# A change to a kernel

A Trainium2 kernel in raw Bass. Each change is traced through the code before it is run; then its result is given, and at the end why.

## The inputs

The reference program's inputs, by name, type and shape:

~~~text
L0_attn_a_x: float32 [8, 512, 1024]
L0_attn_a_wq_w: float32 [1024, 1024]
L0_attn_a_wq_b: float32 [1024]
L0_attn_a_wk_w: float32 [32, 1024]
L0_attn_a_wk_b: float32 [32]
L0_attn_a_wv_w: float32 [32, 1024]
L0_attn_a_wv_b: float32 [32]
L0_attn_a_wo_w: float32 [1024, 1024]
L0_attn_a_wo_b: float32 [1024]
L0_attn_b_w_down: float32 [128, 1024]
L0_attn_b_b_down: float32 [128]
L0_attn_b_w_up: float32 [1024, 128]
L0_attn_b_b_up: float32 [1024]
L0_attn_b_gate1: float32 []
L0_attn_b_hy_in_w: float32 [552, 128]
L0_attn_b_hy_conv_w: float32 [288, 1, 7]
L0_attn_b_hy_conv_b: float32 [288]
L0_attn_b_hy_dt_bias: float32 [4]
L0_attn_b_hy_A_log: float32 [4]
L0_attn_b_hy_D: float32 [4]
L0_attn_b_hy_fcD_w: float32 [4, 256]
L0_attn_b_hy_norm_w: float32 [256]
L0_attn_b_hy_out_w: float32 [128, 256]
L0_ffn_W_base: float32 [1024, 1024]
L0_ffn_b_base: float32 [1024]
L0_ffn_enc0: float32 [32, 1024]
L0_ffn_enc1: float32 [8, 1024]
L0_ffn_coefs0: float32 [3, 1024, 32]
L0_ffn_coefs1: float32 [3, 1024, 8]
L0_ffn_mask0: bool [3, 1024, 32]
L0_ffn_mask1: bool [3, 1024, 8]
~~~

## The kernel

This version passes the check below. Parts that the changes do not touch are left out, as marked.

~~~python
from contextlib import ExitStack
import concourse.bass as bass
from concourse import mybir
P = 128
EPS = 1e-5
ALU = mybir.AluOpType
ACT = mybir.ActivationFunctionType
AX = mybir.AxisListType
F32 = mybir.dt.float32
F32R = mybir.dt.float32r
BF16 = mybir.dt.bfloat16
U8 = mybir.dt.uint8
def attention_program(nc, x, wq_t, wkv_t, wo_t, bq, bkv, kv_scale, bo, ident, ident_b, causal_b, wq_split, x1):
    BATCH, T, D = x.shape
    HEAD = wkv_t.shape[1] // 4
    TILES, CH = T // P, D // P
    GROUPS, GH = D // P, P // HEAD
    HALF = 512
    KROWS = 3 * HEAD
    NG = BATCH * GROUPS
    S_UNITS = [(3, (0,)), (3, (1,)), (3, (2,)), (3, (3,)), (2, (0,)), (2, (1,)), (2, (2,)), (2, (3,)), (1, (0, 1)), (1, (2, 3)),
               (0, (0, 1, 2, 3))]
    T_UNITS = [(0, (0,)), (0, (1,)), (0, (2,)), (0, (3,)), (1, (0,)), (1, (1,)), (1, (2,)), (1, (3,)), (2, (0, 1)), (2, (2, 3)),
               (3, (0, 1, 2, 3))]
    U, FIRST_B = len(S_UNITS), 4
    S0, ST0, PROJ, AV, DEN, MISC = 0, 2, 4, 5, 6, 7
    Y_TILES = 2 * TILES
    DMA = 16
    STACK = 3 * GH * DMA
    with ExitStack() as ctx:
        def sb(name, shape, dt=F32):
            return ctx.enter_context(nc.sbuf_tensor(name, shape, dt))
        def sem(name):
            return ctx.enter_context(nc.semaphore(name))
        wo_hi, wo_lo = sb("wo_hi", [P, CH, D], F32R), sb("wo_lo", [P, CH, D], F32R)
        wkv_hi, wkv_lo = sb("wkv_hi", [P, CH, P], F32R), sb("wkv_lo", [P, CH, P], F32R)
        wq_hi, wq_lo = sb("wq_hi", [P, CH, P], F32R), sb("wq_lo", [P, CH, P], F32R)
        xr = sb("xr", [P, 2, D])
        xn_hi, xn_lo = sb("xn_hi", [P, CH, T], F32R), sb("xn_lo", [P, CH, T], F32R)
        at_hi, at_lo = sb("at_hi", [P, CH, T], F32R), sb("at_lo", [P, CH, T], F32R)
        q_hi, q_lo = sb("q_hi", [P, T], F32R), sb("q_lo", [P, T], F32R)
        q_stack = sb("q_stack", [KROWS + 1, 2, GH, T], F32R)
        k_stack = sb("k_stack", [KROWS + 1, 2, T], F32R)
        v_sb = sb("v_sb", [P, 2, TILES, HEAD])
        ones = sb("ones", [P, HEAD])
        pt = [sb(f"pt_{k}", [P, GH, T - k * P]) for k in range(TILES)]
        top = sb("top", [P, P])
        top_rows = sb("top_rows", [GH * TILES, P], F32R)
        att = sb("att", [P, T])
        stats, mean_var = sb("stats", [P, 2, 2, 6]), sb("mean_var", [P, 2, 2])
        var_eps, inv_std, neg_half = sb("var_eps", [P, 2]), sb("inv_std", [P, 2]), sb("neg_half", [P, 1])
        bo_rows = sb("bo_rows", [P, D])
        bq_sb, bkv_sb, kvs_sb, bkv_scaled = sb("bq_sb", [P, CH]), sb("bkv_sb", [P, 1]), sb("kvs_sb", [P, 1]), sb("bkv_scaled", [P, 1])
        ident_r, causal_r = sb("ident_r", [P, P], F32R), sb("causal_r", [P, P], F32R)
        identb_sb, causal_sb = sb("identb_sb", [P, P], BF16), sb("causal_sb", [P, P], BF16)
        ps = ctx.enter_context(nc.psum_tensor("ps_attn", [P, 8, HALF], F32))
        ident_f = ident_r[:, :].bitcast(F32)
        params_in, stage_in, staged_hi, staged_lo = (sem("params_in"), [sem("stage_in_0"), sem("stage_in_1")], sem("staged_hi"),
                                                     sem("staged_lo"))
        wq_out, setup_done, shift_done, bkv_ready, mask_done = (sem("wq_out"), sem("setup_done"), sem("shift_done"), sem("bkv_ready"),
                                                               sem("mask_done"))
        def wq_chunk(a, b, c):
            return (a if c < CH // 2 else b)[:, 2 * (c % (CH // 2)):2 * (c % (CH // 2)) + 2, :].rearrange("p a m -> p (a m)")
        staged = [(wkv_t.rearrange("(c p) m -> p c m", p=P), wkv_hi[:, :, :], wkv_lo[:, :, :])]
        staged += [(wq_t[c * P:(c + 1) * P, :], wq_chunk(at_hi, at_lo, c), wq_chunk(xn_hi, xn_lo, c)) for c in range(CH)]
        staged += [(wo_t[c * P:(c + 1) * P, :], wo_hi[:, c, :], wo_lo[:, c, :]) for c in range(CH)]
        def stage(n):
            s = xr[:, n % 2, :]
            return s.rearrange("p (c m) -> p c m", c=CH) if n == 0 else s
        with nc.Block() as block:
            @block.sync
            def _(sp):
                for n, (src, _, _) in enumerate(staged):
                    if n >= 2:
                        sp.wait_ge(staged_lo, n - 1)
                    sp.dma_start(stage(n), src).then_inc(stage_in[n % 2], DMA)
                    if 0 <= n - 3 < CH:
                        for part, w in enumerate(staged[n - 2][1:]):
                            sp.dma_start(wq_split[part, :, :, n - 3, :].rearrange("g p m -> p g m"),
                                         w.bitcast(F32).rearrange("p (g m) -> p g m", g=GROUPS)).then_inc(wq_out, DMA)
                sp.wait_ge(wq_out, 2 * CH * DMA)
            @block.gpsimd
            def _(pool):
                nc.gpsimd.memset(neg_half[:, :], -0.5).then_inc(setup_done, 1)
                nc.gpsimd.memset(ones[:, :], 1.0).then_inc(setup_done, 1)
                nc.gpsimd.memset(top[:, :], 0.0).then_inc(setup_done, 1)
                pool.wait_ge(params_in, 6 * DMA)
                nc.gpsimd.tensor_tensor(bkv_scaled[:, :], bkv_sb[:, :], kvs_sb[:, :], ALU.mult).then_inc(bkv_ready, 1)
                pool.wait_ge(setup_done, 3)
            @block.scalar
            def _(act):
                params = [(identb_sb[:, :], ident_b), (causal_sb[:, :], causal_b),
                          (bo_rows[:, :], bo), (bq_sb[:, :], bq), (bkv_sb[:, :], bkv), (kvs_sb[:, :], kv_scale)]
                for dst, src in params:
                    act.dma_start(dst, src).then_inc(params_in, DMA)
                for n, (_, hi, _) in enumerate(staged):
                    act.wait_ge(stage_in[n % 2], DMA * (n // 2 + 1))
                    nc.scalar.copy(hi, stage(n)).then_inc(staged_hi, 1)
                act.wait_ge(bkv_ready, 1)
                act.wait_ge(params_in, 6 * DMA)
            @block.vector
            def _(dve):
                dve.wait_ge(params_in, 6 * DMA)
                nc.vector.memset(k_stack[KROWS:KROWS + 1, :, :].bitcast(F32), -1.0).then_inc(shift_done, 1)
                nc.vector.tensor_copy(ident_r[:, :], identb_sb[:, :]).then_inc(mask_done, 1)
                nc.vector.tensor_copy(causal_r[:, :], causal_sb[:, :]).then_inc(mask_done, 1)
                for n, (_, hi, lo) in enumerate(staged):
                    dve.wait_ge(staged_hi, n + 1)
                    nc.vector.tensor_tensor(lo, stage(n), hi.bitcast(F32), ALU.subtract).then_inc(staged_lo, 1)
                dve.wait_ge(setup_done, 3)
            @block.tensor
            def _(pe):
                pe.wait_ge(mask_done, 2)
                pe.wait_ge(setup_done, 3)
                pe.wait_ge(shift_done, 1)
                pe.wait_ge(staged_lo, len(staged))
        xr_in = [sem("xr_in_0"), sem("xr_in_1")]
        stats_done, mv_done, eps_done, std_done, xn_done = (sem("stats_done"), sem("mv_done"), sem("eps_done"), sem("std_done"),
                                                            sem("xn_done"))
        xt_ready, xhi_done, xlo_done = sem("xt_ready"), sem("xhi_done"), sem("xlo_done")
        kv_ready, kv_done, khi_done, k_done, vt_ready, v_done = (sem("kv_ready"), sem("kv_done"), sem("khi_done"), sem("k_done"),
                                                                 sem("vt_ready"), sem("v_done"))
        wq_in, q_ready, qhi_done, qlo_done, qs_in = sem("wq_in"), sem("q_ready"), sem("qhi_done"), sem("qlo_done"), sem("qs_in")
        s_ready, s_used, top_done, topt_ready, top_rows_done, top_in = (sem("s_ready"), sem("s_used"), sem("top_done"),
                                                                        sem("topt_ready"), sem("top_rows_done"), sem("top_in"))
        st_ready, exp_done, sel_done, a_done, b_done = (sem("st_ready"), sem("exp_done"), sem("sel_done"), sem("a_done"),
                                                        sem("b_done"))
        inv_done, att_done, ohi_done, olo_done = sem("inv_done"), sem("att_done"), sem("ohi_done"), sem("olo_done")
        r_bias, y_ready, y_added, x1_out = sem("r_bias"), sem("y_ready"), sem("y_added"), [sem("x1_out_0"), sem("x1_out_1")]
        def x_load(b, t):
            return (t if b == 0 else TILES * (2 * b - 1) + t) // 2 + 1
        def r_load(b, t):
            return (TILES * 2 * (b + 1) + t if b + 1 < BATCH else TILES * (2 * BATCH - 1) + t) // 2 + 1
        def stored(b, t):
            return 2 * b + t // 2 + 1
        def next_row(M):
            return (M + 2) // GROUPS if (M + 2) % GROUPS == 0 and M + 2 < NG else None
        def last_row(M):
            return M // GROUPS - 1 if M % GROUPS == 0 and M else None
        STEPS = range(-2, NG + 1)
        def inside(G):
            return 0 <= G < NG
        with nc.Block(no_gpsimd_drain=True) as block:
            @block.sync
            def _(sp):
# ... lines 146 to 153 left out
                def load_r(b, t):
                    if t >= 2:
                        sp.wait_ge(x1_out[t % 2], stored(b, t - 2) * DMA)
                    elif b + 1 < BATCH:
                        sp.wait_ge(xt_ready, 2 * (TILES * (b + 1) + t + 3))
                    else:
                        sp.wait_ge(x1_out[t % 2], stored(b - 1, t + 2) * DMA)
                    sp.dma_start(xr[:, t % 2, :], x[b, t * P:(t + 1) * P, :]).then_inc(xr_in[t % 2], DMA)
# ... lines 162 to 164 left out
                def load_wq(G):
                    if G:
                        sp.wait_ge(q_ready, G)
                    for part, w in ((0, wq_hi), (1, wq_lo)):
                        sp.dma_start(w[:, :, :].bitcast(F32), wq_split[part, G % GROUPS]).then_inc(wq_in, DMA)
                def stack(G):
                    sp.wait_ge(qhi_done, G + 1)
                    if G >= 2:
                        sp.wait_ge(st_ready, U * (G - 1))
                    for place, src in ((0, q_hi), (2, q_hi), (1, q_lo)):
                        if place == 1:
                            sp.wait_ge(qlo_done, G + 1)
                        for j in range(GH):
                            sp.dma_start(q_stack[place * HEAD:(place + 1) * HEAD, G % 2, j, :].bitcast(F32),
                                         src[j * HEAD:(j + 1) * HEAD, :].bitcast(F32)).then_inc(qs_in, DMA)
                def shift(G):
                    sp.wait_ge(top_rows_done, G + 1)
                    sp.dma_start(q_stack[KROWS:KROWS + 1, G % 2, :, :].bitcast(F32).rearrange("o j (i t) -> o (j i) t", t=P),
                                 top_rows[:, :].bitcast(F32)).then_inc(top_in, DMA)
                load_x(0, 0)
                load_x(0, 1)
                load_wq(0)
                for M in STEPS:
                    if inside(M):
                        shift(M)
                    if (b := next_row(M)) is not None:
                        load_x(b, 2)
                        load_x(b, 3)
                    if inside(M + 3):
                        load_wq(M + 3)
                    if M % GROUPS == 4 and inside(M + GROUPS):
                        load_x(M // GROUPS + 1, 0)
                        load_x(M // GROUPS + 1, 1)
                    if inside(M + 2):
                        stack(M + 2)
                    if M % GROUPS == GROUPS - 1 and inside(M):
                        load_r(M // GROUPS, 0)
                        load_r(M // GROUPS, 1)
# ... lines 203 to 212 left out
            def _(pool):
                def inv_sqrt(b, t):
                    n = TILES * b + t
                    pool.wait_ge(mv_done, n + 1)
                    nc.gpsimd.tensor_scalar(var_eps[:, t % 2:t % 2 + 1], mean_var[:, t % 2, 1:2], EPS, None, ALU.add).then_inc(eps_done, 1)
                    pool.wait_ge(eps_done, n + 1)
                    nc.gpsimd.tensor_tensor(inv_std[:, t % 2:t % 2 + 1], var_eps[:, t % 2:t % 2 + 1], neg_half[:, :],
                                            ALU.pow).then_inc(std_done, 1)
                def cut(G, k):
                    pool.wait_ge(exp_done, U * G + (4, 8, 10, 11)[k])
                    diagonal = pt[k][:, :, 0:P]
                    nc.gpsimd.affine_select(diagonal, diagonal, [[0, GH], [1, P]], ALU.is_ge, 0.0, base=0,
                                            channel_multiplier=-1).then_inc(sel_done, 1)
                def finish_low(G):
                    pool.wait_ge(ohi_done, G + 1)
                    c = G % GROUPS
                    nc.gpsimd.tensor_tensor(at_lo[:, c, :], att[:, :], at_hi[:, c, :].bitcast(F32), ALU.subtract).then_inc(olo_done, 1)
                def add_bias(b, t):
                    pool.wait_ge(xr_in[t % 2], r_load(b, t) * DMA)
                    nc.gpsimd.tensor_tensor(xr[:, t % 2, :], xr[:, t % 2, :], bo_rows[:, :], ALU.add).then_inc(r_bias, 1)
                for M in STEPS:
                    if M == -2:
                        inv_sqrt(0, 0)
                        inv_sqrt(0, 1)
                    if inside(M - 1):
                        for k in range(1, TILES):
                            cut(M - 1, k)
                    if inside(M):
                        cut(M, 0)
                    if inside(M - 1):
                        finish_low(M - 1)
                    if (b := next_row(M)) is not None:
                        inv_sqrt(b, 2)
                        inv_sqrt(b, 3)
                    if M % GROUPS == 5 and inside(M + GROUPS):
                        inv_sqrt(M // GROUPS + 1, 0)
                        inv_sqrt(M // GROUPS + 1, 1)
                    if (b := last_row(M)) is not None:
                        for t in range(TILES):
                            add_bias(b, t)
            @block.scalar
            def _(act):
                def x_high(b, t):
                    for h, bank in enumerate((PROJ, MISC)):
                        act.wait_ge(xt_ready, 2 * (TILES * b + t) + h + 1)
                        nc.scalar.copy(xn_hi[:, 4 * h:4 * h + 4, t * P:(t + 1) * P],
                                       ps[:, bank, :].rearrange("p (c t) -> p c t", t=P)).then_inc(xhi_done, 1)
                def copy_rows(G):
                    act.wait_ge(topt_ready, G + 1)
                    if G:
                        act.wait_ge(top_in, G * DMA)
                    nc.scalar.copy(top_rows[:, :], ps[0:GH * TILES, MISC, 0:P]).then_inc(top_rows_done, 1)
                def exps(G, units):
                    for u in units:
                        k, heads = T_UNITS[u]
                        n = U * G + u
                        act.wait_ge(st_ready, n + 1)
                        if u == 0 and G:
                            act.wait_ge(a_done, G)
                        if u == FIRST_B and G:
                            act.wait_ge(b_done, G)
                        width = T - k * P
                        nc.scalar.activation(pt[k][:, heads[0]:heads[0] + len(heads), :].rearrange("p j t -> p (j t)"),
                                             ps[:, ST0 + n % 2, 0:width * len(heads)], ACT.Exp).then_inc(exp_done, 1)
                def q_high(G):
                    act.wait_ge(q_ready, G + 1)
                    if G:
                        act.wait_ge(qs_in, G * STACK)
                    nc.scalar.activation(q_hi[:, :], ps[:, PROJ, :], ACT.Identity,
                                         bias=bq_sb[:, G % GROUPS:G % GROUPS + 1]).then_inc(qhi_done, 1)
                def finish_high(G):
                    act.wait_ge(att_done, G + 1)
                    if G % GROUPS == 0 and G:
                        act.wait_ge(y_ready, Y_TILES * (G // GROUPS))
                    nc.scalar.copy(at_hi[:, G % GROUPS, :], att[:, :]).then_inc(ohi_done, 1)
                def kv_out(b):
                    act.wait_ge(kv_ready, b + 1)
                    if b:
                        act.wait_ge(olo_done, GROUPS * b - 2)
                    nc.scalar.activation(att[:, :], ps[:, MISC, :], ACT.Identity, bias=bkv_scaled[:, :],
                                         scale=kvs_sb[:, :]).then_inc(kv_done, 1)
                for M in STEPS:
                    b = next_row(M)
                    if inside(M):
                        copy_rows(M)
                    if b is not None:
                        x_high(b, 0)
                    if inside(M):
                        exps(M, (0, 1))
                    if b is not None:
                        x_high(b, 1)
                    if inside(M):
                        exps(M, (2, 3))
                    if inside(M - 1):
                        finish_high(M - 1)
                    if inside(M):
                        exps(M, (4, 5))
                    if b is not None:
                        x_high(b, 2)
                    elif inside(M + 2):
                        q_high(M + 2)
                    if inside(M):
                        exps(M, (6, 7, 8, 9, 10))
                    if b is not None:
                        x_high(b, 3)
                        kv_out(b)
                        q_high(M + 2)
            @block.vector
            def _(dve):
                def moments(b, t):
                    n = TILES * b + t
                    dve.wait_ge(xr_in[t % 2], x_load(b, t) * DMA)
                    for h in range(2):
                        nc.vector.bn_stats(stats[:, t % 2, h, :], xr[:, t % 2, h * HALF:(h + 1) * HALF]).then_inc(stats_done, 1)
                    dve.wait_ge(stats_done, 2 * (n + 1))
                    nc.vector.bn_aggr(mean_var[:, t % 2, :], stats[:, t % 2, :, :]).then_inc(mv_done, 1)
                def normalise(b, t):
                    n = TILES * b + t
                    dve.wait_ge(mv_done, n + 1)
                    dve.wait_ge(std_done, n + 1)
                    nc.vector.tensor_scalar(xr[:, t % 2, :], xr[:, t % 2, :], mean_var[:, t % 2, 0:1], inv_std[:, t % 2:t % 2 + 1],
                                            ALU.subtract, ALU.mult).then_inc(xn_done, 1)
                def x_low(b, t):
                    for h, bank in enumerate((PROJ, MISC)):
                        dve.wait_ge(xhi_done, 2 * (TILES * b + t) + h + 1)
                        cols = (slice(None), slice(4 * h, 4 * h + 4), slice(t * P, (t + 1) * P))
                        nc.vector.tensor_tensor(xn_lo[cols], ps[:, bank, :].rearrange("p (c t) -> p c t", t=P),
                                                xn_hi[cols].bitcast(F32), ALU.subtract).then_inc(xlo_done, 1)
                def tops(G, units):
                    for u in units:
                        i, heads = S_UNITS[u]
                        n = U * G + u
                        width = (i + 1) * P
                        dve.wait_ge(s_ready, n + 1)
                        if u == 0 and G:
                            dve.wait_ge(topt_ready, G)
                        out = top[:, 0:GH * TILES].rearrange("p (j i) -> p j i", i=TILES)[:, heads[0]:heads[0] + len(heads), i]
                        nc.vector.tensor_reduce(out, ps[:, S0 + n % 2, 0:width * len(heads)].rearrange("p (j k) -> p j k", k=width),
                                                      AX.X, ALU.max).then_inc(s_used, 1)
                def divide(G):
                    dve.wait_ge(b_done, G + 1)
                    if G:
                        dve.wait_ge(olo_done, G)
                    nc.vector.reciprocal(att[:, :], ps[:, DEN, :]).then_inc(inv_done, 1)
                    dve.wait_ge(inv_done, G + 1)
                    nc.vector.tensor_tensor(att[:, :], ps[:, AV, :], att[:, :], ALU.mult).then_inc(att_done, 1)
                def q_low(G):
                    dve.wait_ge(qhi_done, G + 1)
                    if G:
                        dve.wait_ge(qs_in, G * STACK)
                    nc.vector.scalar_tensor_tensor(q_lo[:, :], ps[:, PROJ, :], bq_sb[:, G % GROUPS:G % GROUPS + 1],
                                                   q_hi[:, :].bitcast(F32), ALU.add, ALU.subtract).then_inc(qlo_done, 1)
                def kv_in(b):
                    dve.wait_ge(kv_done, b + 1)
                    nc.vector.tensor_copy(k_stack[0:KROWS, b % 2, :], att[0:KROWS, :]).then_inc(khi_done, 1)
                    dve.wait_ge(khi_done, b + 1)
                    low = slice(2 * HEAD, 3 * HEAD)
                    nc.vector.tensor_tensor(k_stack[low, b % 2, :], att[low, :], k_stack[low, b % 2, :].bitcast(F32),
                                            ALU.subtract).then_inc(k_done, 1)
                    dve.wait_ge(vt_ready, b + 1)
                    nc.vector.tensor_copy(v_sb[:, b % 2, :, :], ps[:, MISC, 0:TILES * HEAD].rearrange("p (k d) -> p k d", d=HEAD)
                                          ).then_inc(v_done, 1)
                def add_residual(b):
                    for n in range(Y_TILES):
                        t, h = divmod(n, 2)
                        dve.wait_ge(r_bias, TILES * b + t + 1)
                        dve.wait_ge(y_ready, Y_TILES * b + n + 1)
                        half = xr[:, t % 2, h * HALF:(h + 1) * HALF]
                        nc.vector.tensor_tensor(half, ps[:, (MISC, PROJ)[n % 2], :], half, ALU.add).then_inc(y_added, 1)
                for M in STEPS:
                    b = next_row(M)
                    if M == -2:
                        for t in range(2):
                            moments(0, t)
                            normalise(0, t)
                    if b is not None:
                        x_low(b, 0)
                    if inside(M + 1):
                        tops(M + 1, (0, 1))
                    if inside(M - 1):
                        divide(M - 1)
                    if inside(M + 1):
                        tops(M + 1, (2, 3))
                    if b is not None:
                        x_low(b, 1)
                        moments(b, 2)
                    if inside(M + 1):
                        tops(M + 1, (4, 5))
                    if b is not None:
                        normalise(b, 2)
                        moments(b, 3)
                    if inside(M + 1):
                        tops(M + 1, (6, 7))
                    if b is not None:
                        x_low(b, 2)
                        normalise(b, 3)
                    if inside(M + 1):
                        tops(M + 1, (8,))
                    if b is None and inside(M + 2):
                        q_low(M + 2)
                    if inside(M + 1):
                        tops(M + 1, (9, 10))
                    if b is not None:
                        x_low(b, 3)
                        kv_in(b)
                        q_low(M + 2)
                    if M % GROUPS == 5 and inside(M + GROUPS):
                        for t in range(2):
                            moments(M // GROUPS + 1, t)
                            normalise(M // GROUPS + 1, t)
                    if (b := last_row(M)) is not None:
                        add_residual(b)
            @block.tensor
            def _(pe):
                def split_product(out, a_hi, a_lo, b_hi, b_lo, first, last):
                    nc.tensor.matmul(out, a_hi, b_hi, start=first, stop=False)
                    nc.tensor.matmul(out, a_lo, b_hi, start=False, stop=False)
                    return nc.tensor.matmul(out, a_hi, b_lo, start=False, stop=last)
                def q_part(G, chunks):
                    for c in chunks:
                        if c == 0:
                            pe.wait_ge(wq_in, (G + 1) * 2 * DMA)
                            if G % GROUPS:
                                pe.wait_ge(qlo_done, G)
                            if G % GROUPS == 3 and G >= GROUPS:
                                pe.wait_ge(y_added, Y_TILES * (G // GROUPS))
                        mm = split_product(ps[:, PROJ, :], wq_hi[:, c, :], wq_lo[:, c, :], xn_hi[:, c, :], xn_lo[:, c, :],
                                           c == 0, c == CH - 1)
                    if c == CH - 1:
                        mm.then_inc(q_ready, 1)
                def transposes(b, t):
                    n = TILES * b + t
                    pe.wait_ge(xn_done, n + 1)
                    for h, bank in enumerate((PROJ, MISC)):
                        if t:
                            pe.wait_ge(xlo_done, 2 * (n - 1) + h + 1)
                        elif b and h == 0:
                            pe.wait_ge(qlo_done, GROUPS * b)
                        elif b:
                            pe.wait_ge(top_rows_done, GROUPS * b - 1)
                        for c in range(4):
                            mm = nc.tensor.transpose(ps[:, bank, c * P:(c + 1) * P],
                                                     xr[:, t % 2, (4 * h + c) * P:(4 * h + c + 1) * P], ident_f)
                        mm.then_inc(xt_ready, 1)
# ... lines 457 to 468 left out
                def scores(G, u):
                    i, heads = S_UNITS[u]
                    n, b = U * G + u, G // GROUPS
                    width = (i + 1) * P
                    if u == 0:
                        pe.wait_ge(qs_in, (G + 1) * STACK)
                        if G % GROUPS == 0:
                            pe.wait_ge(k_done, b + 1)
                    if n >= 2:
                        pe.wait_ge(s_used, n - 1)
                    bank = ps[:, S0 + n % 2, 0:width * len(heads)]
                    for m, j in enumerate(heads):
                        nc.tensor.matmul(bank[:, m * width:(m + 1) * width], q_stack[0:KROWS, G % 2, j, i * P:(i + 1) * P],
                                         k_stack[0:KROWS, b % 2, 0:width], start=(m == 0), stop=False)
                    diagonal = bank.rearrange("p (j k) -> p j k", k=width)[:, :, i * P:width]
                    nc.tensor.matmul(diagonal, ident_r[:, :], causal_r[:, None, :].to_broadcast([P, len(heads), P]),
                                     start=False, stop=True).then_inc(s_ready, 1)
# ... lines 486 to 513 left out
                def weigh_first(G):
                    pe.wait_ge(sel_done, TILES * G + 1)
                    if G:
                        pe.wait_ge(att_done, G)
                    weigh(G, (0,), a_done)
                def weigh_rest(G):
                    pe.wait_ge(sel_done, TILES * (G + 1))
                    weigh(G, (1, 2, 3), b_done)
                def output(b):
                    pe.wait_ge(olo_done, GROUPS * (b + 1))
                    for n in range(Y_TILES):
                        t, h = divmod(n, 2)
                        if n >= 2:
                            pe.wait_ge(y_added, Y_TILES * b + n - 1)
                        elif n == 1:
                            pe.wait_ge(qlo_done, min(GROUPS * (b + 1) + 3, NG))
                        else:
                            pe.wait_ge(top_rows_done, min(GROUPS * (b + 1) + 1, NG))
                        tok, out = slice(t * P, (t + 1) * P), slice(h * HALF, (h + 1) * HALF)
                        for c in range(CH):
                            mm = split_product(ps[:, (MISC, PROJ)[n % 2], :], at_hi[:, c, tok], at_lo[:, c, tok], wo_hi[:, c, out],
                                               wo_lo[:, c, out], c == 0, c == CH - 1)
                        mm.then_inc(y_ready, 1)
                for M in STEPS:
                    b = next_row(M)
                    project = b is None and inside(M + 2)
                    if project:
                        q_part(M + 2, (0, 1, 2))
                    if inside(M):
                        tops_turned(M)
                    if project:
                        q_part(M + 2, (3,))
                    if b is not None:
                        transposes(b, 0)
                    if inside(M + 1):
                        scores(M + 1, 0)
                        scores(M + 1, 1)
                    if inside(M - 1):
                        weigh_rest(M - 1)
                    for u in range(U):
                        if inside(M):
                            turned_scores(M, u)
                        if u + 2 < U and inside(M + 1):
                            scores(M + 1, u + 2)
                        if u == 1 and b is not None:
                            transposes(b, 1)
                        if project and u in (1, 3, 4, 5):
                            q_part(M + 2, ({1: 4, 3: 5, 4: 6, 5: 7}[u],))
                        if u == 5 and inside(M):
                            weigh_first(M)
                        if u == 5 and b is not None:
                            transposes(b, 2)
                    if b is not None:
                        transposes(b, 3)
                        kv(b)
                        q_part(M + 2, range(CH))
                        values(b)
                    if (b := last_row(M)) is not None:
                        output(b)
def mixer_program(nc, x1, w, c, out):
    L, T, D = x1.shape
    PB = P // L
    TILES = 4
    STEPS = T // (PB * TILES)
    CH = D // P
    HALF = 512
    COLS = TILES * P
    DM = 128
    DIN, NH, DST, TAPS = 2 * DM, 4, 16, 7
    HD = DIN // NH
    C_ROW = 32
    RANK = w["enc"].shape[0]
    EXPERTS = w["coefs"].shape[2]
    SCALING = 0.5
    SP_STEPS = 13
    DMA = 16
    ORDER = [
# ... lines 591 to 607 left out
    with ExitStack() as ctx:
        def sb(name, shape, dt=F32):
            return ctx.enter_context(nc.sbuf_tensor("m_" + name, shape, dt))
        def sem(name):
            return ctx.enter_context(nc.semaphore("m_" + name))
# ... lines 613 to 647 left out
        ps = ctx.enter_context(nc.psum_tensor("ps_mixer", [P, 8, HALF], F32))
        PARAMS = (len(names) + len(con) + 1) * DMA
# ... lines 650 to 653 left out
        setup, small, gate_exp, a_exp = sem("setup"), sem("small"), sem("gate_exp"), sem("a_exp")
        def stage(n):
            return xs[:, 0, n % 2, :]
        with nc.Block() as block:
            @block.sync
            def _(sp):
                for dst, n in ((coef, "coefs"), (mask[:], "masks")):
                    sp.dma_start(dst, w[n]).then_inc(coefs_in, DMA)
                for n in range(2 * CH + 1):
                    if 2 <= n < CH + 2:
                        if n - 2 < CH - 1:
                            sp.wait_ge(basis_part, n - 1)
                        else:
                            sp.wait_ge(basis_ready, 2)
                    elif n >= CH + 2:
                        sp.wait_ge(sum_done, n - CH - 1)
                    src = (c["dft_t"][n * P:(n + 1) * P, :] if n < CH else
                           w["base_t"][(n - CH) * P:(n - CH + 1) * P, :] if n < 2 * CH else w["down_t"])
                    sp.dma_start(stage(n), src).then_inc(stage_in[n % 2], DMA)
            @block.gpsimd
            def _(pool):
                nc.gpsimd.memset(neg_half[:, :], -0.5).then_inc(setup, 1)
                nc.gpsimd.memset(cb_fw[:, :, :], 0.0).then_inc(setup, 1)
                nc.gpsimd.memset(cb_bw[:, :, :], 0.0).then_inc(setup, 1)
                pool.wait_ge(setup, 3)
            @block.scalar
            def _(act):
                for n in names:
                    act.dma_start(par[n][:], w[n]).then_inc(params_in, DMA)
                for n in con:
                    act.dma_start(con[n][:], c[n]).then_inc(params_in, DMA)
                act.dma_start(enc, w["enc"]).then_inc(params_in, DMA)
                act.wait_ge(params_in, PARAMS)
                nc.scalar.activation(alpha[:, :], par["gate"][:, :], ACT.Exp, scale=-1.0).then_inc(gate_exp, 1)
                nc.scalar.activation(a_row[:, :], par["a_log"][:, :], ACT.Exp).then_inc(a_exp, 1)
                for n in range(CH + 1):
                    act.wait_ge(sum_done, n + 1)
                    if n < CH:
                        nc.scalar.copy(w_hi[:, n, :], xn[:, n % 2, :]).then_inc(whi_done, 1)
                    else:
                        nc.scalar.copy(wd_hi[:, :, :], xn[:, n % 2, :].rearrange("p (c m) -> p c m", c=CH)).then_inc(whi_done, 1)
            @block.vector
            def _(dve):
                dve.wait_ge(coefs_in, 2 * DMA)
                nc.vector.tensor_tensor(wsum3[:, :, :, :], coef[:, :, :, :], mask[:, :, :, :], ALU.mult).then_inc(wsum_step, 1)
                dve.wait_ge(wsum_step, 1)
                nc.vector.tensor_tensor(wsum[:, :, :], wsum3[:, :, 0, :], wsum3[:, :, 1, :], ALU.add).then_inc(wsum_step, 1)
                for n in range(2, EXPERTS):
                    dve.wait_ge(wsum_step, n)
                    nc.vector.tensor_tensor(wsum[:, :, :], wsum[:, :, :], wsum3[:, :, n, :], ALU.add).then_inc(
                        wsum_done if n == EXPERTS - 1 else wsum_step, 1)
                dve.wait_ge(params_in, PARAMS)
                dve.wait_ge(gate_exp, 1)
                nc.vector.tensor_scalar(keep[:, :], alpha[:, :], 1.0, None, ALU.add).then_inc(small, 1)
                dve.wait_ge(small, 1)
                nc.vector.reciprocal(alpha[:, :], keep[:, :]).then_inc(small, 1)
                dve.wait_ge(small, 2)
                nc.vector.tensor_scalar(keep[:, :], alpha[:, :], -1.0, 1.0, ALU.mult, ALU.add).then_inc(small, 1)
                nc.vector.tensor_scalar(skip[:, :], alpha[:, :], 1.0, None, ALU.add).then_inc(small, 1)
                dve.wait_ge(a_exp, 1)
                nc.vector.tensor_scalar(a_row[:, :], a_row[:, :], -1.0, None, ALU.mult).then_inc(small, 1)
                for k in range(2):
                    nc.vector.tensor_scalar(wout[:, k, :], par["wout_t"][:, k, :], par["norm_w"][:, k:k + 1], None,
                                            ALU.mult).then_inc(small, 1)
                dve.wait_ge(basis_ready, 2)
                nc.vector.tensor_copy(basis[:, :].rearrange("r (h n) -> r h n", h=2), ps[0:RANK, 0:2, :]).then_inc(basis_done, 1)
                for n in range(CH + 1):
                    dve.wait_ge(stage_in[(n + CH) % 2], DMA * ((n + CH) // 2 + 1))
                    if n >= 2:
                        dve.wait_ge(wlo_done, n - 1)
                    if n < CH:
                        dve.wait_ge(delta_ready, 2 * (n + 1))
                        nc.vector.scalar_tensor_tensor(xn[:, n % 2, :].rearrange("p (h n) -> p h n", h=2),
                                                       ps[:, 2 + 2 * (n % 2):4 + 2 * (n % 2), :], SCALING,
                                                       stage(n + CH).rearrange("p (h n) -> p h n", h=2), ALU.mult, ALU.add
                                                       ).then_inc(sum_done, 1)
                    else:
                        nc.vector.tensor_copy(xn[:, n % 2, :], stage(n + CH)).then_inc(sum_done, 1)
                    dve.wait_ge(whi_done, n + 1)
                    if n < CH:
                        nc.vector.tensor_tensor(w_lo[:, n, :], xn[:, n % 2, :], w_hi[:, n, :].bitcast(F32),
                                                ALU.subtract).then_inc(wlo_done, 1)
                    else:
                        nc.vector.tensor_tensor(wd_lo[:, :, :], xn[:, n % 2, :].rearrange("p (c m) -> p c m", c=CH),
                                                wd_hi[:, :, :].bitcast(F32), ALU.subtract).then_inc(wlo_done, 1)
            @block.tensor
            def _(pe):
                pe.wait_ge(wsum_done, 1)
                for n in range(CH):
                    pe.wait_ge(stage_in[n % 2], DMA * (n // 2 + 1))
                    for h in range(2):
                        mm = nc.tensor.matmul(ps[0:RANK, h, :], wsum[:, n, :], stage(n)[:, h * HALF:(h + 1) * HALF],
                                              start=(n == 0), stop=(n == CH - 1))
                        if n == CH - 1:
                            mm.then_inc(basis_ready, 1)
                        elif h == 1:
                            mm.then_inc(basis_part, 1)
                pe.wait_ge(params_in, PARAMS)
                pe.wait_ge(basis_done, 1)
                for n in range(CH):
                    if n >= 2:
                        pe.wait_ge(sum_done, n - 1)
                    for h in range(2):
                        nc.tensor.matmul(ps[:, 2 + 2 * (n % 2) + h, :], enc[:, n * P:(n + 1) * P],
                                         basis[:, h * HALF:(h + 1) * HALF], start=True, stop=True).then_inc(delta_ready, 1)
# ... lines 759 to 786 left out
        def step(i, gen, nxt):
            def runs(stage):
                kind = stage[1][0] if isinstance(stage[1], tuple) else 3
                return (i if kind == 3 else nxt) is not None
# ... lines 791 to 798 left out
            with nc.Block(no_gpsimd_drain=True) as block:
                @block.sync
                def _(sp):
                    if nxt is not None:
                        for t in range(TILES):
                            sp.dma_start(xs[:, 1 - gen, t, :], x1_v[nxt, t]).then_inc(x_in[t], DMA)
                    if i is not None:
                        for t in range(TILES):
                            sp.wait_ge(y_added, 2 * (gemms.index(events.index((3, t))) + 1))
                            sp.dma_start(out_v[i, t], xs[:, gen, t, :]).then_inc(out_sent, DMA)
                        sp.wait_ge(out_sent, TILES * DMA)
                @block.gpsimd
                def _(pool):
                    def inv_sqrt(e):
                        pool.wait_ge(mv_done, e + 1)
                        s = slice(e % 2, e % 2 + 1)
                        nc.gpsimd.tensor_scalar(var_eps[:, s], mean_var[:, e % 2, 1:2], EPS, None, ALU.add).then_inc(eps_done, 1)
                        pool.wait_ge(eps_done, e + 1)
                        nc.gpsimd.tensor_tensor(inv_std[:, s], var_eps[:, s], neg_half[:, 0:1], ALU.pow).then_inc(std_done, 1)
# ... lines 818 to 857 left out
                def _(act):
                    def x_high(e):
                        for h in range(2):
                            act.wait_ge(xt_ready, 2 * e + h + 1)
                            nc.scalar.copy(xt_hi[:, e % 2, 4 * h:4 * h + 4, :],
                                           ps[:, XT0 + h, :].rearrange("p (c t) -> p c t", t=P)).then_inc(xhi_done, 1)
# ... lines 864 to 898 left out
                    def h_back(q):
                        for k in range(2):
                            act.wait_ge(yf_ready, 2 * q + k + 1)
                            nc.scalar.copy(yn_feat[:, k, :], ps[:, 4 + k, :]).then_inc(yf_done, 1)
                    def h_out(q):
                        if q == 0:
                            act.wait_ge(o_ready, 1)
                            nc.scalar.copy(h_next[:, :], ps[:, 6, :]).then_inc(h_new, 1)
                    hydra = {"h_in": h_in, "h_gates": h_gates, "h_cb": h_cb, "h_norm": h_norm, "h_back": h_back, "h_out": h_out}
                    for name, what, *_ in order:
# ... lines 909 to 915 left out
                def _(dve):
                    def norm(e):
# ... lines 918 to 933 left out
                        nc.vector.tensor_scalar(xn[:, e % 2, :], stream, mean_var[:, e % 2, 0:1], inv_std[:, e % 2:e % 2 + 1],
                                                ALU.subtract, ALU.mult).then_inc(xn_done, 1)
                    def x_low(e):
                        for h in range(2):
                            dve.wait_ge(xhi_done, 2 * e + h + 1)
                            part = (slice(None), e % 2, slice(4 * h, 4 * h + 4), slice(None))
                            nc.vector.tensor_tensor(xt_lo[part], ps[:, XT0 + h, :].rearrange("p (c t) -> p c t", t=P),
                                                    xt_hi[part].bitcast(F32), ALU.subtract).then_inc(xlo_done, 1)
                    def add(e, h):
                        g = gemms.index(e)
# ... lines 944 to 952 left out
                    def h_in(q):
# ... lines 954 to 957 left out
                        nc.vector.scalar_tensor_tensor(dt_tmp[:, :, :], dt_raw[:, :, :], -1.0, dt_raw[:, :, :], ALU.mult,
                                                       ALU.min).then_inc(nabs_done, 1)
                    def h_conv(q, part):
                        taps = 3 * (TAPS - 1) * q
                        for j in range(1, 4) if part == 0 else range(4, TAPS):
# ... lines 963 to 975 left out
                            if j == 3:
                                dve.wait_ge(sp_inv, 2 * q + 1)
                                nc.vector.reciprocal(sp_t[:, :, :], sp_t[:, :, :]).then_inc(sp_inv, 1)
                    def h_gates(q):
                        dve.wait_ge(sp_done, q + 1)
# ... lines 981 to 1072 left out
                    def transposes(e):
                        pe.wait_ge(xn_done, e + 1)
                        for h in range(2):
                            if e:
                                pe.wait_ge(xlo_done, 2 * (e - 1) + h + 1)
                            for k in range(4):
                                mm = nc.tensor.transpose(ps[:, XT0 + h, k * P:(k + 1) * P],
                                                         xn[:, e % 2, (4 * h + k) * P:(4 * h + k + 1) * P], con["ident"][:, :])
                            mm.then_inc(xt_ready, 1)
# ... lines 1082 to 1224 left out
def kernel(**inputs):
# ... lines 1226 to 1232 left out
    att = {n[len("L0_attn_a_"):]: v for n, v in a.items() if n.startswith("L0_attn_a_")}
# ... lines 1234 to 1236 left out
    L, T, D = x.shape
    head = att["wk_w"].shape[0]
    PB = P // L
    NH, DIN = hyd["hy_fcD_w"].shape
    DM = hyd["w_down"].shape[0]
    DST = (hyd["hy_in_w"].shape[0] - 2 * DIN - 2 * NH) // 2
    TAPS = hyd["hy_conv_w"].shape[2]
    C_ROW = 32
    def rows(v, n=P):
        return np.broadcast_to(v.reshape(1, -1), (n, v.size))
# ... lines 1247 to 1260 left out
    kv_scale = np.ones((P, 1), f32)
# ... lines 1262 to 1292 left out
    def declare(group, prefix):
        aps = {}
        for n, v in group.items():
            v = arrays[prefix + n] = np.ascontiguousarray(v)
            aps[n] = nc.dram_tensor(prefix + n, v.shape, mb.dt.from_np(v.dtype), kind="ExternalInput").ap()
        return aps
    at, mx, cn = declare(attn, "in_a_"), declare(mix, "in_m_"), declare(consts, "in_c_")
    out = nc.dram_tensor("out_0", x.shape, F32, kind="ExternalOutput").ap()
    wq_split = nc.dram_tensor("wq_split", (2, D // P, P, D // P, P), F32).ap()
    x1 = nc.dram_tensor("x1", x.shape, F32).ap()
# ... lines 1303 to 1308 left out
~~~

## The check

Each version is built for the chip and then run in the instruction-level simulator with its race detector on. The run must end, and the outputs must be finite and agree with the reference within bounds. A version can fail by a data race, a semaphore race, a deadlock, NaN or inf, wrong values, a read of memory that it has not written, or a refusal by the build. The simulator fills memory that was never written with NaN and refuses most reads of bytes that still belong to an earlier tile. The race detector takes semaphore waits and drains, with what follows from them, as order. Queue order serves between TensorE's matmuls and transposes, except in the row-tile case below; on another engine it does not order a compute instruction's write after an earlier compute instruction's read, whatever the distance. It also counts as data races, when nothing orders them, two engines on one PSUM bank and 32-partition quadrant, reads included; two matmuls from different row tiles of one tiling mode into one bank and quadrant; and two Pool instructions in which different Q7 cores both read or both write the same 16 partitions, the cores being counted from each operand's start partition. A wait on an engine's compute instruction covers its earlier compute instructions. Most reads of SBUF or PSUM bytes last written under another tensor's name are refused, padding included.

## Change 1, to the kernel above

~~~diff
--- before.py
+++ after.py
@@ -26,7 +26,7 @@
     S0, ST0, PROJ, AV, DEN, MISC = 0, 2, 4, 5, 6, 7
     Y_TILES = 2 * TILES
     DMA = 16
-    STACK = 3 * GH * DMA
+    STACK = 3 * DMA
     with ExitStack() as ctx:
         def sb(name, shape, dt=F32):
             return ctx.enter_context(nc.sbuf_tensor(name, shape, dt))
@@ -61,6 +61,10 @@
                                                                sem("mask_done"))
         def wq_chunk(a, b, c):
             return (a if c < CH // 2 else b)[:, 2 * (c % (CH // 2)):2 * (c % (CH // 2)) + 2, :].rearrange("p a m -> p (a m)")
+        def turned(w, n):
+            return w.rearrange("p (g j d) -> p g d j", j=GH, d=HEAD) if 1 <= n <= CH else w
+        def straight(w, n):
+            return w.rearrange("p (g d j) -> p g d j", j=GH, d=HEAD) if 1 <= n <= CH else w
         staged = [(wkv_t.rearrange("(c p) m -> p c m", p=P), wkv_hi[:, :, :], wkv_lo[:, :, :])]
         staged += [(wq_t[c * P:(c + 1) * P, :], wq_chunk(at_hi, at_lo, c), wq_chunk(xn_hi, xn_lo, c)) for c in range(CH)]
         staged += [(wo_t[c * P:(c + 1) * P, :], wo_hi[:, c, :], wo_lo[:, c, :]) for c in range(CH)]
@@ -90,12 +94,12 @@
             @block.scalar
             def _(act):
                 params = [(identb_sb[:, :], ident_b), (causal_sb[:, :], causal_b),
-                          (bo_rows[:, :], bo), (bq_sb[:, :], bq), (bkv_sb[:, :], bkv), (kvs_sb[:, :], kv_scale)]
+                          (bo_rows[:, :], bo), (bq_sb[:, :], bq.rearrange("(j d) c -> d j c", j=GH)), (bkv_sb[:, :], bkv), (kvs_sb[:, :], kv_scale)]
                 for dst, src in params:
                     act.dma_start(dst, src).then_inc(params_in, DMA)
                 for n, (_, hi, _) in enumerate(staged):
                     act.wait_ge(stage_in[n % 2], DMA * (n // 2 + 1))
-                    nc.scalar.copy(hi, stage(n)).then_inc(staged_hi, 1)
+                    nc.scalar.copy(straight(hi, n), turned(stage(n), n)).then_inc(staged_hi, 1)
                 act.wait_ge(bkv_ready, 1)
                 act.wait_ge(params_in, 6 * DMA)
             @block.vector
@@ -106,7 +110,8 @@
                 nc.vector.tensor_copy(causal_r[:, :], causal_sb[:, :]).then_inc(mask_done, 1)
                 for n, (_, hi, lo) in enumerate(staged):
                     dve.wait_ge(staged_hi, n + 1)
-                    nc.vector.tensor_tensor(lo, stage(n), hi.bitcast(F32), ALU.subtract).then_inc(staged_lo, 1)
+                    nc.vector.tensor_tensor(straight(lo, n), turned(stage(n), n), straight(hi.bitcast(F32), n),
+                                            ALU.subtract).then_inc(staged_lo, 1)
                 dve.wait_ge(setup_done, 3)
             @block.tensor
             def _(pe):
@@ -174,9 +179,8 @@
                     for place, src in ((0, q_hi), (2, q_hi), (1, q_lo)):
                         if place == 1:
                             sp.wait_ge(qlo_done, G + 1)
-                        for j in range(GH):
-                            sp.dma_start(q_stack[place * HEAD:(place + 1) * HEAD, G % 2, j, :].bitcast(F32),
-                                         src[j * HEAD:(j + 1) * HEAD, :].bitcast(F32)).then_inc(qs_in, DMA)
+                        sp.dma_start(q_stack[place * HEAD:(place + 1) * HEAD, G % 2, :, :].bitcast(F32).rearrange("p j t -> p (j t)"),
+                                     src[:, :].bitcast(F32)).then_inc(qs_in, DMA)
                 def shift(G):
                     sp.wait_ge(top_rows_done, G + 1)
                     sp.dma_start(q_stack[KROWS:KROWS + 1, G % 2, :, :].bitcast(F32).rearrange("o j (i t) -> o (j i) t", t=P),
@@ -239,10 +243,11 @@
                             cut(M - 1, k)
                     if inside(M):
                         cut(M, 0)
+                    if (b := next_row(M)) is not None:
+                        inv_sqrt(b, 2)
                     if inside(M - 1):
                         finish_low(M - 1)
-                    if (b := next_row(M)) is not None:
-                        inv_sqrt(b, 2)
+                    if b is not None:
                         inv_sqrt(b, 3)
                     if M % GROUPS == 5 and inside(M + GROUPS):
                         inv_sqrt(M // GROUPS + 1, 0)
@@ -303,16 +308,18 @@
                         x_high(b, 1)
                     if inside(M):
                         exps(M, (2, 3))
-                    if inside(M - 1):
-                        finish_high(M - 1)
                     if inside(M):
                         exps(M, (4, 5))
                     if b is not None:
                         x_high(b, 2)
-                    elif inside(M + 2):
+                    if inside(M - 1):
+                        finish_high(M - 1)
+                    if inside(M):
+                        exps(M, (6, 7))
+                    if b is None and inside(M + 2):
                         q_high(M + 2)
                     if inside(M):
-                        exps(M, (6, 7, 8, 9, 10))
+                        exps(M, (8, 9, 10))
                     if b is not None:
                         x_high(b, 3)
                         kv_out(b)
@@ -349,12 +356,15 @@
                         out = top[:, 0:GH * TILES].rearrange("p (j i) -> p j i", i=TILES)[:, heads[0]:heads[0] + len(heads), i]
                         nc.vector.tensor_reduce(out, ps[:, S0 + n % 2, 0:width * len(heads)].rearrange("p (j k) -> p j k", k=width),
                                                       AX.X, ALU.max).then_inc(s_used, 1)
+                def invert(G, part):
+                    if part == 0:
+                        dve.wait_ge(b_done, G + 1)
+                        if G:
+                            dve.wait_ge(olo_done, G)
+                    cols = slice(part * P, (part + 1) * P)
+                    nc.vector.reciprocal(att[:, cols], ps[:, DEN, cols]).then_inc(inv_done, 1)
                 def divide(G):
-                    dve.wait_ge(b_done, G + 1)
-                    if G:
-                        dve.wait_ge(olo_done, G)
-                    nc.vector.reciprocal(att[:, :], ps[:, DEN, :]).then_inc(inv_done, 1)
-                    dve.wait_ge(inv_done, G + 1)
+                    dve.wait_ge(inv_done, TILES * (G + 1))
                     nc.vector.tensor_tensor(att[:, :], ps[:, AV, :], att[:, :], ALU.mult).then_inc(att_done, 1)
                 def q_low(G):
                     dve.wait_ge(qhi_done, G + 1)
@@ -387,17 +397,18 @@
                             normalise(0, t)
                     if b is not None:
                         x_low(b, 0)
+                    for part in range(TILES):
+                        if inside(M + 1):
+                            tops(M + 1, ((0, 1), (2,), (3,), (4,))[part])
+                        if inside(M - 1):
+                            invert(M - 1, part)
+                        if b is not None and part == 1:
+                            x_low(b, 1)
+                            moments(b, 2)
                     if inside(M + 1):
-                        tops(M + 1, (0, 1))
+                        tops(M + 1, (5,))
                     if inside(M - 1):
                         divide(M - 1)
-                    if inside(M + 1):
-                        tops(M + 1, (2, 3))
-                    if b is not None:
-                        x_low(b, 1)
-                        moments(b, 2)
-                    if inside(M + 1):
-                        tops(M + 1, (4, 5))
                     if b is not None:
                         normalise(b, 2)
                         moments(b, 3)
@@ -406,12 +417,10 @@
                     if b is not None:
                         x_low(b, 2)
                         normalise(b, 3)
-                    if inside(M + 1):
-                        tops(M + 1, (8,))
                     if b is None and inside(M + 2):
                         q_low(M + 2)
                     if inside(M + 1):
-                        tops(M + 1, (9, 10))
+                        tops(M + 1, (8, 9, 10))
                     if b is not None:
                         x_low(b, 3)
                         kv_in(b)
@@ -538,18 +547,18 @@
                     b = next_row(M)
                     project = b is None and inside(M + 2)
                     if project:
-                        q_part(M + 2, (0, 1, 2))
+                        q_part(M + 2, (0,))
                     if inside(M):
                         tops_turned(M)
                     if project:
-                        q_part(M + 2, (3,))
+                        q_part(M + 2, (1, 2))
                     if b is not None:
                         transposes(b, 0)
+                    if inside(M - 1):
+                        weigh_rest(M - 1)
                     if inside(M + 1):
                         scores(M + 1, 0)
                         scores(M + 1, 1)
-                    if inside(M - 1):
-                        weigh_rest(M - 1)
                     for u in range(U):
                         if inside(M):
                             turned_scores(M, u)
@@ -557,8 +566,8 @@
                             scores(M + 1, u + 2)
                         if u == 1 and b is not None:
                             transposes(b, 1)
-                        if project and u in (1, 3, 4, 5):
-                            q_part(M + 2, ({1: 4, 3: 5, 4: 6, 5: 7}[u],))
+                        if project and u in (0, 1, 2, 4, 6):
+                            q_part(M + 2, ({0: 3, 1: 4, 2: 5, 4: 6, 6: 7}[u],))
                         if u == 5 and inside(M):
                             weigh_first(M)
                         if u == 5 and b is not None:
~~~

### Trace

1. The hunks, in order.
- `STACK` goes from 3\*GH\*DMA to 3\*DMA (`qs_in` waits).
- New views `turned` and `straight`, for staged entries 1 to CH.
- `bq` is loaded through a "d j c" view.
- The ACT `hi` copy and the DVE `lo` subtract use those views (`xr`, `at_*`, `xn_*` staging).
- `stack`: one DMA per place instead of GH (`q_stack`, `q_hi`, `q_lo`).
- Pool: `inv_sqrt(b, 2)` moves ahead of `finish_low`.
- ACT: `finish_high` and `q_high` move later.
- DVE: the reciprocal is cut into four `invert` parts (`att`, bank 6, `inv_done`), `divide` waits TILES\*(G+1), and `tops` is interleaved anew.
- PE: the `q_part` pieces (bank 4) are spread out, and `weigh_rest` moves ahead of `scores` 0 and 1.

2. Sizes. `wkv_hi` has P columns and `HEAD = wkv_t.shape[1] // 4`, so HEAD=32, GH=4, KROWS=96. `xr` rows are two halves, so D=1024, CH=GROUPS=8. `mixer`-style T: bank views of HALF=512 hold `xr`'s four transposed chunks, and `ps[:, PROJ, :]` into `q_hi` gives T=512, TILES=4. No buffer grows.

3. Is the permutation coherent? The source column is g\*128+j\*32+d, and the destination g\*128+d\*4+j. `wq_split` therefore yields q rows p=d\*4+j. The bias view puts bq[j\*32+d, c] at flat row d\*4+j, the same order. The stack DMA sends source (4d+j, t) to destination row place\*32+d, column j\*512+t, which is `q_stack[.., j, t]`. Place 0 and 2 are high and place 1 is low, as before. K rows come from the `wkv` entry n=0, which `1 <= n <= CH` leaves alone; wo entries start at n=9 and are also untouched. Values agree.

4. Are the new engine operands legal? Each has partitions plus three free dimensions: (8,128),(32,1),(4,32) for the source. The Trainium skill's DVE page describes an instruction layout with three 3-D patterns, and its SBUF page keeps the partitions apart from the step/count pairs. The passing `wsum3` multiply also names three free dimensions on `tensor_tensor`. Partition steps stay in dim 0. `lo` is written after `staged_hi`, and the store in `sp` still waits `staged_lo`.

5. Are the DMAs legal? The destination is [32, 2048] against source [128, 512], 65536 elements each. Dim 0 alone steps partitions on both SBUF sides, so the DMA page's warning about partition steps in later dims is not met. The slow dims 32 and 128 both divide by 16: an engine reads 8 rows × 512 and writes 2 rows × 2048, 4096 each way. For bq, [32,4,8] in DRAM against [128,8] gives 64 elements per engine on both sides. Whether the builder demands equal shapes is not printed; `shift` sends [16,128] into [1,16,128], which already differs in rank but not by a regrouping. Some build risk stays open here.

6. `qs_in` counts. Per G there are three DMAs of 16, so 48. For G=0, scores wait 48; `q_high(1)` waits 48; `stack(1)` needs `qhi_done` 2, hence every DMA of G=0 has landed before the next three issue. Middle G=8: `q_high(8)` waits 384 and scores wait 432. No count can be filled by a later stack.

7. `inv_done` counts. G=0: four increments, wait 4; G=7: wait 32. Columns 0:128 to 384:512 cover `att`. Part 0 waits `b_done` G+1 and `olo_done` G, so earlier readers of `att` are finished. Bank 6 is rewritten only by weigh_first, which waits `att_done`, and by weigh_rest, which stands behind it on PE; `weigh` is left out, but its callers are printed.

8. Does `weigh_rest` moving ahead of `scores` drop an order on `att`? `kv_in(1)` on DVE reads `att` at M=6, and `invert(6, 0)` writes it at M=7. Queue order does not cover write after read. Earlier, `b_done` 7 came behind scores(8,0), which waits `k_done` 2; now it does not. However, DVE runs `tops(8, (0, 1))` before `invert(6, 0)`, and that waits `s_ready` from scores(8,0), itself behind `pe.wait_ge(k_done, b + 1)`. The order survives by that path. `kv_out(1)` waits `olo_done` 6, after `finish_low(5)`, the last reader.

9. Bank 7 across rows: does `tops_turned(7)` overwrite what `kv_in(1)` reads for V? `q_part(9, (0,))` still precedes it and waits `qlo_done` 9, and `q_low(8)` follows the V copy on DVE. After `output(0)`, `q_part(11, (0,))` waits `y_added` 8 before `tops_turned(9)`. Chunk 0 staying in front keeps both. Bank 4's accumulation is interleaved only with other banks.

10. Deadlock at M=6, b=1. PE at u=5 needs scores(7,7), so tops through 5, all before `divide` on DVE. Then weigh_first(6) needs `att_done` 6: `divide(5)` needs `b_done` 6, given earlier. It also needs cut(6,0), hence exps 0 to 3. transposes(1,2) needs `normalise(1, 2)`, hence `inv_sqrt(1, 2)`. Would that sit behind `finish_low(5)`, which needs `finish_high(5)`, now behind `x_high(1, 2)`, which needs transposes(1,2)? The Pool hunk puts `inv_sqrt(b, 2)` first, so the cycle is absent. `moments(1, 2)` also precedes `divide`. Afterwards `inv_sqrt(1, 3)` follows `finish_low(5)`, and DVE `normalise(1, 3)` comes after `x_low(1, 2)`; nothing there needs tops 8. scores(7,10) at u=8 waits tops 8, which then runs.

11. `x_low(1, 1)` sits after tops 2: it needs transposes(1,1) at u=1, behind scores(7,3), which needs tops through 1. `moments(1, 2)` needs load_x, whose body is left out but unchanged. No loop shows.

12. Ordinary step, M=2. `q_part(4, 7)` comes at u=6, behind scores(3,8), which needs tops 6. ACT `q_high(4)` follows exps 7, which need turned 7 at u=7. The turned_scores body is left out; a two-bank reuse wait would need exps 5, already ahead. DVE `q_low(4)` follows tops 7, so scores(3,9) is not blocked; scores(3,10) waits tops 8 after `q_low`. SP `load_wq(5)` waits `q_ready` 5, then `stack(4)` waits `qhi_done` 5 and `st_ready` 33, all in this step.

13. Ends. M=-2: `inv_sqrt(0, 2)` waits `moments(0, 2)`, which needs nothing of `divide`. M=-1: tops of 0 and q of 1 only. M=NG: inverts and `divide` of NG-1, then finish_high and finish_low, then `output`. M=8: `finish_high(7)` needs no later unit. M=9: `finish_high(8)` waits `y_ready` 8 from `output(0)`.

14. Do moved `inv_sqrt` and `normalise` race? `mean_var[:, 0]` is rewritten by `moments(1, 2)`; `mv_done` for that tile comes later on DVE than `normalise(1, 0)`, and Pool waits it before writing `inv_std`. All these Pool instructions start at partition 0, so cores own the same partitions.

15. Weighing: no fault was found in values, counts, order or progress. The riskiest new access is the write to `att` by `invert(6, 0)`, closed by tops' wait on `s_ready` behind `k_done`. The nearest deadlock is closed by `inv_sqrt(b, 2)` standing before `finish_low`. What remains is a builder refusal of the regrouped DMA shapes. The forecast is a pass.

Verdict before the run: it passes the check (chance of passing: 82 in 100).

### Result

The version passed the check. It also gave the right result on a Trainium2 chip.

## Why change 1 passed

A near version deadlocked:

~~~text
DeadlockException: Deadlock detected!
simulate(): machine quiescent with 35 timeline(s) still parked — deadlock:
  core 0 I-1199: parked on SemWait { wait: SyncWait { sync_type: semaphore, id: 144, ant_name: Some("ohi_done"), wait_mode: sem_ge_imm, wait_value: Some(6), wait_reg: None }, receive_overhead_ns: 35 }
  core 0 I-2184: parked on SemWait { wait: SyncWait { sync_type: semaphore, id: 117, ant_name: Some("xt_ready"), wait_mode: sem_ge_imm, wait_value: Some(13), wait_reg: None }, receive_overhead_ns: 8 }
[cut]
~~~

From that version to this one:

~~~diff
--- before.py
+++ after.py
@@ -244,8 +244,9 @@
                     if inside(M):
                         cut(M, 0)
+                    if (b := next_row(M)) is not None:
+                        inv_sqrt(b, 2)
                     if inside(M - 1):
                         finish_low(M - 1)
-                    if (b := next_row(M)) is not None:
-                        inv_sqrt(b, 2)
+                    if b is not None:
                         inv_sqrt(b, 3)
                     if M % GROUPS == 5 and inside(M + GROUPS):
~~~

The easiest place to break was M = 6, where `b = next_row(6)` is 1. ACT now runs `x_high(b, 2)` before `finish_high(M - 1)`. `x_high(1, 2)` first waits `xt_ready` 2·(4+2)+1 = 13, which PE's `transposes(1, 2)` raises after `xn_done` 7. That comes from `normalise(1, 2)`, which waits `std_done` 7 from Pool's `inv_sqrt(1, 2)`.

In the near version Pool ran `finish_low(5)` before that call, and `finish_low(5)` waits `ohi_done` 6 from `finish_high(5)`, queued on ACT behind `x_high(1, 2)`. The message shows both ends: one instruction parked on `ohi_done` 6, another on `xt_ready` 13. The DVE and PE links are read from the code, since the message is cut.

The line `inv_sqrt(b, 2)`, now placed before `finish_low(M - 1)`, breaks the cycle. Its own predecessors on Pool need only exps 0 to 3 of G = 6, which ACT issues before `x_high(1, 2)`. `moments(1, 2)` comes before `divide(5)` on DVE.

In the kernel before the change, `finish_high` stood ahead of `x_high(b, 2)`, so `finish_low` first was harmless. The deciding rule comes from the code: each engine's stream stops at its `wait_ge`, so the waits of all streams must form no cycle. The message confirms it.

The trace in hindsight. The forecast was right. Step 10 decided it: it asked whether `inv_sqrt(1, 2)` would sit behind `finish_low(5)`, followed the loop through `finish_high(5)`, `x_high(1, 2)` and `transposes(1, 2)`, and closed it with the Pool order. The near run shows that very loop.



Step 7's statement that bank 6 is "rewritten only by weigh_first" and by the weigh_rest behind it rests on the left-out `weigh`. Step 12 guesses at the wait in the left-out `turned_scores`, and step 11 relies on the left-out body of `load_x`. The result settles step 5's open doubt: the build accepts the regrouped shapes [128, 512] into [32, 2048]. The simulator and chip results also bear out the values.

To carry over. When a change moves a wait-bearing helper later in one engine's stream, follow what the helpers now ahead of it wait for through the other engines, and check that none of those producers is queued behind a wait on the moved helper.
